# A change to a kernel

A Trainium2 kernel in Tile for eight cores. Each change is traced through the code before it is run; then its result is given, and at the end why.

## The inputs

From the reference program:

~~~python
kernel_name = 'mk_perceiver_d1_seqx_r4_7af662'
~~~

The reference program's inputs, by name, type and shape, before any split over the cores:

~~~text
x: bfloat16 [64, 32, 256]
ctx_1024: bfloat16 [64, 257, 256]
L0_xattn_Wq: bfloat16 [256, 256]
L0_xattn_bq: bfloat16 [256]
L0_xattn_Wk: bfloat16 [256, 256]
L0_xattn_bk: bfloat16 [256]
L0_xattn_Wv: bfloat16 [256, 256]
L0_xattn_bv: bfloat16 [256]
L0_xattn_Wo: bfloat16 [256, 256]
L0_xattn_bo: bfloat16 [256]
L0_attn_ln1_w: bfloat16 [256]
L0_attn_ln2_w: bfloat16 [256]
L0_attn_time_decay: bfloat16 [256]
L0_attn_time_first: bfloat16 [256]
L0_attn_time_mix_k: bfloat16 [256]
L0_attn_time_mix_v: bfloat16 [256]
L0_attn_time_mix_r: bfloat16 [256]
L0_attn_W_key: bfloat16 [256, 256]
L0_attn_W_value: bfloat16 [256, 256]
L0_attn_W_recept: bfloat16 [256, 256]
L0_attn_W_out: bfloat16 [256, 256]
L0_attn_time_mix_k2: bfloat16 [256]
L0_attn_time_mix_r2: bfloat16 [256]
L0_attn_W_key2: bfloat16 [256, 1024]
L0_attn_W_value2: bfloat16 [1024, 256]
L0_attn_W_recept2: bfloat16 [256, 256]
L0_ffn_w_gate: bfloat16 [8, 256]
L0_ffn_W1: bfloat16 [8, 256, 1024]
L0_ffn_b1: bfloat16 [8, 1024]
L0_ffn_W2: bfloat16 [8, 1024, 256]
L0_ffn_b2: bfloat16 [8, 256]
~~~

## The kernel

This version passes the check below.

~~~python
from concourse import bass, mybir
from concourse.masks import make_identity
from concourse.kernels.custom_comms.mesh import tile_mesh_allgather_device
F32 = mybir.dt.float32
BF = mybir.dt.bfloat16
ALU = mybir.AluOpType
ACT = mybir.ActivationFunctionType
AX = mybir.AxisListType
CORES = ("core_a", "core_b", "hbm")
NB, T, C = 8, 32, 256
NK = 257
NE, HID = 8, 1024
E20 = 485165195.40979
EM20 = 2.061153622438558e-09
def input_shard_spec():
    return {"x": (CORES, None, None), "ctx_1024": (CORES, None, None)}
def kernel(tc, ins, outs):
    nc = tc.nc
    V, S, G, PE, SY = nc.vector, nc.scalar, nc.gpsimd, nc.tensor, nc.sync
    x_in = ins["x"][:, :, :].flatten_outer_dims()
    ctx_in = ins["ctx_1024"][:, :, :].flatten_outer_dims()
    out = outs[0][:, :, :].flatten_outer_dims()
    import contextlib
    with contextlib.ExitStack() as es:
        cst = es.enter_context(tc.sbuf_pool(name="cst", bufs=1))
        wk = es.enter_context(tc.sbuf_pool(name="wk", bufs=2))
        ps = es.enter_context(tc.psum_pool(name="ps", bufs=1))
        def ptile(shape, tag, bufs, dt=F32):
            return ps.tile(shape, dt, tag=tag, bufs=bufs, name=tag)
        def pj(shape):
            return ptile(shape, "pj", 2)
        def wT(name):
            t = cst.tile([128, 2, 256], BF, name=name + "_T")
            SY.dma_start_transpose(out=t[:], in_=ins[name][:, :])
            return t
        x_sb = cst.tile([128, 2, C], BF, name="x_sb")
        S.dma_start(out=x_sb[:], in_=x_in.rearrange("(n p) c -> p n c", p=128))
        cT = cst.tile([128, 2, NB * NK + 8], BF, tag="cT", name="cT")
        WkT = wT("L0_xattn_Wk")
        SY.dma_start_transpose(out=cT[:, :, 0:512], in_=ctx_in[0:512, :])
        WqT = wT("L0_xattn_Wq")
        WvT = wT("L0_xattn_Wv")
        SY.dma_start_transpose(out=cT[:, :, 512:1024], in_=ctx_in[512:1024, :])
        ctail = cst.tile([128, 2, 16], BF, name="ctail")
        SY.dma_start_transpose(out=cT[:, :, 1024:1536], in_=ctx_in[1024:1536, :])
        SY.dma_start_transpose(out=cT[:, :, 1536:2048], in_=ctx_in[1536:2048, :])
        SY.dma_start_transpose(out=ctail[:], in_=ctx_in[2040:2056, :])
        WoT = wT("L0_xattn_Wo")
        vnames = ["L0_xattn_bq", "L0_xattn_bv", "L0_attn_ln1_w", "L0_attn_ln2_w",
                  "L0_attn_time_mix_k", "L0_attn_time_mix_v", "L0_attn_time_mix_r",
                  "L0_attn_time_mix_k2", "L0_attn_time_mix_r2",
                  "L0_attn_time_decay", "L0_attn_time_first"]
        nv = len(vnames)
        vrows = cst.tile([2 * nv, 128], BF, name="vrows")
        for i, n in enumerate(vnames):
            S.dma_start(out=vrows[2 * i:2 * i + 2, :], in_=ins[n][:].rearrange("(c p) -> c p", p=128))
        b1rows = cst.tile([64, 128], BF, name="b1rows")
        S.dma_start(out=b1rows[:], in_=ins["L0_ffn_b1"][:, :].rearrange("e (h p) -> (e h) p", p=128))
        gaterow = cst.tile([NE, C], BF, name="gaterow")
        S.dma_start(out=gaterow[:], in_=ins["L0_ffn_w_gate"][:, :])
        bo_b = cst.tile([128, C], BF, name="bo_b")
        S.dma_start(out=bo_b[:], in_=ins["L0_xattn_bo"][:].partition_broadcast(128))
        b2pad = cst.tile([128, C], BF, name="b2pad")
        identf = cst.tile([128, 128], F32, name="identf")
        make_identity(nc, identf[:])
        ident = cst.tile([128, 128], BF, name="ident")
        V.tensor_copy(ident[:], identf[:])
        mask4 = cst.tile([128, 2, 4], F32, name="mask4")
        V.memset(mask4[:], 0.25)
        G.affine_select(out=mask4[:], in_=mask4[:], compare_op=ALU.is_ge, fill=0.0, base=0,
                        pattern=[[-64, 2], [-16, 4]], channel_multiplier=1)
        G.affine_select(out=mask4[:], in_=mask4[:], compare_op=ALU.is_ge, fill=0.0, base=15,
                        pattern=[[64, 2], [16, 4]], channel_multiplier=-1)
        m4 = cst.tile([128, 4], F32, name="m4")
        V.tensor_tensor(m4[:], mask4[:, 0, :], mask4[:, 1, :], ALU.add)
        rowm = cst.tile([128, 2], F32, name="rowm")
        V.memset(rowm[:], 0.0)
        V.memset(rowm[0:64, 0:1], 1.0)
        V.memset(rowm[64:128, 1:2], 1.0)
        nhalf = cst.tile([128, 2], F32, name="nhalf")
        V.memset(nhalf[:], -0.5)
        ones_bf = cst.tile([128, 128], BF, name="ones_bf")
        V.memset(ones_bf[:], 1.0)
        Vb = cst.tile([128, NB, 3, 16, 17], BF, name="Vb")
        G.memset(Vb[:], 1.0)
        V.memset(b2pad[:], 0.0)
        S.dma_start(out=b2pad[0:NE, :], in_=ins["L0_ffn_b2"][:, :])
        wr = {}
        for n in ["L0_attn_W_key", "L0_attn_W_value", "L0_attn_W_recept", "L0_attn_W_out",
                  "L0_attn_W_key2", "L0_attn_W_recept2", "L0_attn_W_value2"]:
            k, m = ins[n].shape
            t = cst.tile([128, k // 128, m], BF, name=n + "_sb")
            G.dma_start(out=t[:], in_=ins[n][:, :].rearrange("(c p) m -> p c m", p=128))
            wr[n] = t
        W1s, W2s = [], []
        for e in range(NE):
            t = cst.tile([128, 2, HID], BF, name=f"W1_{e}")
            G.dma_start(out=t[:], in_=ins["L0_ffn_W1"][e, :, :].rearrange("(c p) m -> p c m", p=128))
            W1s.append(t)
            t = cst.tile([128, 8, C], BF, name=f"W2_{e}")
            G.dma_start(out=t[:], in_=ins["L0_ffn_W2"][e, :, :].rearrange("(c p) m -> p c m", p=128))
            W2s.append(t)
        def ln_stats(src_ap, tag):
            st = wk.tile([128, 6], F32, tag=tag + "st", name=tag + "st")
            V.bn_stats(st[:], src_ap)
            mv = wk.tile([128, 2], F32, tag=tag + "mv", name=tag + "mv")
            V.bn_aggr(mv[:], st[:])
            return mv
        def rpow(var_ap, eps, tag, n=1):
            a = wk.tile([128, n], F32, tag=tag + "a", name=tag + "a")
            V.tensor_scalar(a[:], var_ap, eps, None, ALU.add)
            r = wk.tile([128, n], F32, tag=tag + "r", name=tag + "r")
            G.tensor_tensor(r[:], a[:], nhalf[:, 0:n], ALU.pow)
            return r
        tp = ptile([128, 2 * nv], "tr", 1, BF)
        PE.transpose(tp[:, 0:2 * nv], vrows[:], ident[0:2 * nv, 0:2 * nv])
        vec = cst.tile([128, nv, 2], F32, name="vec")
        V.tensor_copy(vec[:].rearrange("p a b -> p (a b)"), tp[:, 0:2 * nv])
        vi = {n: i for i, n in enumerate(vnames)}
        def vcol(n, c):
            return vec[:, vi[n], c:c + 1]
        xn = cst.tile([128, 2, C], BF, name="xn")
        for n in range(2):
            mv = ln_stats(x_sb[:, n, :], "x")
            rs = rpow(mv[:, 1:2], 1e-5, "x")
            V.tensor_scalar(xn[:, n, :], x_sb[:, n, :], mv[:, 0:1], rs[:], ALU.subtract, ALU.mult)
        xnT = cst.tile([128, 2, 256], BF, name="xnT")
        tp = ptile([128, 2, 256], "tr", 1, BF)
        for c in range(2):
            for n in range(2):
                PE.transpose(tp[:, c, n * 128:(n + 1) * 128], xn[:, n, c * 128:(c + 1) * 128], ident[:])
        V.tensor_copy(xnT[:], tp[:])
        qps = pj([128, 2, 256])
        for h in range(2):
            for c in range(2):
                PE.matmul(qps[:, h, :], WqT[:, c, h * 128:(h + 1) * 128], xnT[:, c, :], start=c == 0, stop=c == 1)
        QT = cst.tile([128, 2, 256], BF, name="QT")
        for h in range(2):
            V.tensor_scalar(QT[:, h, :], qps[:, h, :], vcol("L0_xattn_bq", h), None, ALU.add)
        Qm = cst.tile([128, 2, NB, 4, T], BF, name="Qm")
        for j in range(4):
            V.tensor_scalar(Qm[:, :, :, j, :], QT[:].rearrange("p h (b t) -> p h b t", t=T), m4[:, j:j + 1], None, ALU.mult)
        V.tensor_copy(cT[:, :, 2048:2056], ctail[:, :, 8:16])
        bvb = cst.tile([128, 2, 128], BF, name="bvb")
        for c in range(2):
            V.tensor_scalar(bvb[:, c, :], ones_bf[:], vcol("L0_xattn_bv", c), None, ALU.mult)
        cps = pj([128, C])
        for c in range(2):
            PE.matmul(cps[:], bvb[:, c, :], WoT[:, c, :], start=c == 0, stop=c == 1)
        cb = cst.tile([128, C], F32, name="cb")
        V.tensor_tensor(cb[:], cps[:], bo_b[:], ALU.add)
        xres = cst.tile([128, 2, C], F32, name="xres")
        for n in range(2):
            G.tensor_tensor(xres[:, n, :], x_sb[:, n, :], cb[:], ALU.add)
        klp = pj([128, 2, 8])
        clast = cT[:, :, NK - 1::NK]
        for h in range(2):
            for c in range(2):
                PE.matmul(klp[:, h, :], WkT[:, c, h * 128:(h + 1) * 128], clast[:, c, :], start=c == 0, stop=c == 1)
        KLm = cst.tile([128, 2, 8, 2], BF, name="KLm")
        for g in range(2):
            V.tensor_scalar(KLm[:, :, :, g], klp[:], rowm[:, g:g + 1], None, ALU.mult)
        slp = pj([128, NB, 2, 2])
        for b in range(NB):
            for h in range(2):
                PE.matmul(slp[:, b, :, h], Qm[:, h, b, :, :].rearrange("p j t -> p (j t)"), KLm[:, h, b, :], start=True, stop=True)
        SLn = cst.tile([128, NB, 4], F32, name="SLn")
        V.tensor_scalar(SLn[:], slp[:].rearrange("p b g h -> p b (g h)"), -1.0, None, ALU.mult)
        onem = cst.tile([128, nv, 2], F32, name="onem")
        V.tensor_scalar(onem[:], vec[:], -1.0, 1.0, ALU.mult, ALU.add)
        RS1 = (1.0 + 1e-6) ** -0.5
        def mixw(wname, lnname, mixname, scale):
            w = wr[wname]
            m = w.shape[2]
            r = cst.tile([128, 2, 2, m], BF, name=wname + "_mx")
            for c in range(2):
                for s in range(2):
                    a = (vec if s == 0 else onem)[:, vi[mixname], c:c + 1]
                    f = wk.tile([128, 1], F32, tag="mixf", bufs=4, name="mixf")
                    V.tensor_scalar(f[:], a, vcol(lnname, c), scale, ALU.mult, ALU.mult)
                    V.tensor_scalar(r[:, c, s, :], w[:, c, :], f[:], None, ALU.mult)
            return r
        Wkm = mixw("L0_attn_W_key", "L0_attn_ln1_w", "L0_attn_time_mix_k", RS1)
        Wvm = mixw("L0_attn_W_value", "L0_attn_ln1_w", "L0_attn_time_mix_v", RS1)
        Wrm = mixw("L0_attn_W_recept", "L0_attn_ln1_w", "L0_attn_time_mix_r", RS1)
        Wk2m = mixw("L0_attn_W_key2", "L0_attn_ln2_w", "L0_attn_time_mix_k2", 1.0)
        Wr2m = mixw("L0_attn_W_recept2", "L0_attn_ln2_w", "L0_attn_time_mix_r2", 1.0)
        ewt = cst.tile([128, 2], F32, name="ewt")
        S.activation(ewt[:], vec[:, vi["L0_attn_time_decay"], :], ACT.Exp)
        V.tensor_scalar(ewt[:], ewt[:], -1.0, -20.0, ALU.mult, ALU.max)
        ew = cst.tile([128, 2], F32, name="ew")
        S.activation(ew[:], ewt[:], ACT.Exp)
        D0 = cst.tile([128, 2, 2, 4, 33], F32, name="D0")
        G.memset(D0[:], 0.0)
        for c in range(2):
            for a in range(2):
                for b in range(4):
                    V.tensor_scalar(D0[:, a, c, b, 1:33], ones_bf[:, 0:32], ew[:, c:c + 1], None, ALU.mult)
        tp = ptile([128, 64], "tr", 1, BF)
        PE.transpose(tp[:, 0:64], b1rows[:], ident[0:64, 0:64])
        b1T = cst.tile([128, 64], F32, name="b1T")
        V.tensor_copy(b1T[:], tp[:, 0:64])
        tp = ptile([128, 2, 8], "tr", 1, BF)
        for c in range(2):
            PE.transpose(tp[:, c, :], gaterow[:, c * 128:(c + 1) * 128], ident[0:8, 0:8])
        gT = cst.tile([128, 2, 8], BF, name="gT")
        V.tensor_copy(gT[:], tp[:])
        x3 = cst.tile([128, 2, C], F32, name="x3")
        xT3 = cst.tile([128, 2, 256], BF, name="xT3")
        cwpad = cst.tile([128, 2, 128], BF, name="cwpad")
        G.memset(cwpad[:], 0.0)
        cwall = cst.tile([128, 2, NE], F32, name="cwall")
        def attn_batch(b):
            KT = wk.tile([128, 2, 256], BF, tag="KT", bufs=2, name="KT")
            kp = pj([128, 2, 256])
            for h in range(2):
                for c in range(2):
                    PE.matmul(kp[:, h, :], WkT[:, c, h * 128:(h + 1) * 128],
                              cT[:, c, NK * b:NK * b + 256], start=c == 0, stop=c == 1)
            S.copy(KT[:], kp[:])
            sp = ptile([128, 2, 2, 256], "S", 2)
            for h in range(2):
                for g in range(2):
                    PE.matmul(sp[:, g, h, :], Qm[64 * g:64 * g + 64, h, b, :, :].rearrange("p j t -> p (j t)"),
                              KT[64 * g:64 * g + 64, h, :], start=True, stop=True)
            mx = wk.tile([128, 4], F32, tag="mx", name="mx")
            V.tensor_reduce(mx[:], sp[:].rearrange("p g h k -> p (g h) k"), AX.X, ALU.max, negate=True)
            nm = wk.tile([128, 4], F32, tag="nm", name="nm")
            V.tensor_tensor(nm[:], mx[:], SLn[:, b, :], ALU.min)
            P = wk.tile([128, 4, 256], BF, tag="P", bufs=3, name="P")
            for h in range(2):
                for g in range(2):
                    i = 2 * g + h
                    S.activation(P[:, i, :], sp[:, g, h, :], ACT.Exp, bias=nm[:, i:i + 1])
            PT = wk.tile([128, 8, 128], BF, tag="PT", bufs=4, name="PT")
            SY.dma_start_transpose(out=PT[:], in_=P[:].rearrange("p a k -> p (a k)"))
            pl = wk.tile([128, 4], F32, tag="pl", name="pl")
            V.tensor_tensor(pl[:], nm[:], SLn[:, b, :], ALU.subtract)
            plb = wk.tile([128, 4], F32, tag="plb", name="plb")
            S.activation(plb[:], pl[:], ACT.Exp)
            D = wk.tile([128, 4, 128], BF, tag="D", bufs=4, name="D")
            G.tensor_tensor(D[:], ident[:].unsqueeze(1).to_broadcast([128, 4, 128]),
                            plb[:].unsqueeze(2).to_broadcast([128, 4, 128]), ALU.mult)
            vp = pj([128, 2, 256])
            for k in range(2):
                for c in range(2):
                    PE.matmul(vp[:, k, :], cT[:, c, NK * b + k * 128:NK * b + k * 128 + 128], WvT[:, c, :],
                              start=c == 0, stop=c == 1)
            for k in range(2):
                V.tensor_copy(Vb[:, b, k, :, 0:16], vp[:, k, :].rearrange("p (h d) -> p h d", d=16))
            vl = pj([128, 256])
            for c in range(2):
                PE.matmul(vl[:], cT[:, c, NK * b + 256:NK * b + 257].to_broadcast([128, 128]), WvT[:, c, :],
                          start=c == 0, stop=c == 1)
            V.tensor_copy(Vb[:, b, 2, :, 0:16], vl[:].rearrange("p (h d) -> p h d", d=16))
            return PT, D
        def pv_group(n, pts):
            pv = ptile([128, 16, 17], "pv", 1)
            for h in range(16):
                hh, g, j = h // 8, (h // 4) % 2, h % 4
                i = 2 * g + hh
                for k in range(3):
                    for b4 in range(4):
                        PT, D = pts[b4]
                        lh = PT[:, 2 * i + k, j * 32:j * 32 + 32] if k < 2 else D[:, i, j * 32:j * 32 + 32]
                        PE.matmul(pv[32 * b4:32 * b4 + 32, h, :], lh, Vb[:, n * 4 + b4, k, h, :],
                                  start=k == 0, stop=k == 2)
            rec = wk.tile([128, 16], F32, tag="rec", name="rec")
            V.reciprocal(rec[:], pv[:, :, 16])
            O = wk.tile([128, C], BF, tag="O", name="O")
            V.tensor_tensor(O[:].rearrange("p (h d) -> p h d", d=16), pv[:, :, 0:16],
                            rec[:].unsqueeze(2).to_broadcast([128, 16, 16]), ALU.mult)
            return O
        def transpose2(src, dst_ap, eng):
            tp = ptile([128, 2, 128], "tr", 1, BF)
            for c in range(2):
                PE.transpose(tp[:, c, :], src[:, c * 128:(c + 1) * 128], ident[:])
            eng(dst_ap, tp[:])
        hTs = []
        for n in range(2):
            a = cst.tile([128, 2, 4, 33], BF, name=f"hT{n}")
            b_ = cst.tile([128, 2, 2, 4, 32], BF, name=f"h2T{n}")
            X = cst.tile([128, 2, 2, 4, 33], F32, name=f"X{n}")
            G.memset(a[:], 0.0)
            G.memset(b_[:], 0.0)
            G.memset(X[:], 0.0)
            hTs.append((a, b_, X))
        def rwkv(n, O):
            hT, h2T, X = hTs[n]
            OT = wk.tile([128, 2, 128], BF, tag="OT", name="OT")
            transpose2(O, OT[:], V.tensor_copy)
            ap = pj([128, C])
            for c in range(2):
                PE.matmul(ap[:], OT[:, c, :], WoT[:, c, :], start=c == 0, stop=c == 1)
            x1 = wk.tile([128, C], F32, tag="x1", bufs=1, name="x1")
            V.tensor_tensor(x1[:], ap[:], xres[:, n, :], ALU.add)
            mv = ln_stats(x1[:], "l1")
            a2 = wk.tile([128, 2], F32, tag="a2", name="a2")
            V.tensor_scalar(a2[:, 0:1], mv[:, 1:2], 1e-5, None, ALU.add)
            V.tensor_scalar(a2[:, 1:2], mv[:, 1:2], 1e-11 / (1.0 + 1e-6), None, ALU.add)
            r2 = wk.tile([128, 2], F32, tag="r2", name="r2")
            G.tensor_tensor(r2[:], a2[:], nhalf[:], ALU.pow)
            h = wk.tile([128, C], BF, tag="h", name="h")
            V.tensor_scalar(h[:], x1[:], mv[:, 0:1], r2[:, 1:2], ALU.subtract, ALU.mult)
            xnl = wk.tile([128, C], F32, tag="xnl", bufs=1, name="xnl")
            V.tensor_scalar(xnl[:], x1[:], mv[:, 0:1], r2[:, 0:1], ALU.subtract, ALU.mult)
            transpose2(h, hT[:, :, :, 1:33], lambda d, s: V.tensor_copy(d, s.rearrange("p c (b t) -> p c b t", t=32)))
            def cur(t, c):
                return t[:, c, :, 1:33]
            def prv(t, c):
                return t[:, c, :, 0:32]
            kv = pj([128, 2, 2, 128])
            for a, W in enumerate((Wkm, Wvm)):
                for m in range(2):
                    for c in range(2):
                        for s, v_ in enumerate((cur, prv)):
                            PE.matmul(kv[:, a, m, :], W[:, c, s, m * 128:(m + 1) * 128], v_(hT, c),
                                      start=c + s == 0, stop=c + s == 2)
            rr = pj([128, 2, 128])
            for m in range(2):
                for c in range(2):
                    for s, v_ in enumerate((cur, prv)):
                        PE.matmul(rr[:, m, :], Wrm[:, c, s, m * 128:(m + 1) * 128], v_(hT, c),
                                  start=c + s == 0, stop=c + s == 2)
            E = wk.tile([128, 2, 2, 128], F32, tag="E", bufs=1, name="E")
            S.activation(E[:, 0, :, :], kv[:, 0, :, :], ACT.Exp)
            for c in range(2):
                S.activation(E[:, 1, c, :], kv[:, 0, c, :], ACT.Exp, bias=vcol("L0_attn_time_first", c))
            ez = wk.tile([128, 2, 128], F32, tag="ez", bufs=1, name="ez")
            S.activation(ez[:], rr[:], ACT.Exp, scale=-1.0)
            r4 = lambda t: t.rearrange("p (b t) -> p b t", t=32)
            for c in range(2):
                V.tensor_scalar(X[:, 1, c, :, 1:33], r4(E[:, 0, c, :]), E20, EM20, ALU.min, ALU.max)
                V.tensor_tensor(X[:, 0, c, :, 1:33], X[:, 1, c, :, 1:33], r4(kv[:, 1, c, :]), ALU.mult)
            V.tensor_scalar(E[:, 1, :, :], E[:, 1, :, :], E20, EM20, ALU.min, ALU.max)
            ev = wk.tile([128, 2, 128], F32, tag="ev", bufs=1, name="ev")
            V.tensor_tensor(ev[:], E[:, 1, :, :], kv[:, 1, :, :], ALU.mult)
            Sc = wk.tile([128, 2, 2, 4, 33], F32, tag="Sc", bufs=1, name="Sc")
            fl = lambda t: t.rearrange("p a c b t -> p (a c b t)")
            V.tensor_tensor_scan(fl(Sc[:]), fl(D0[:]), fl(X[:]), 0.0, ALU.mult, ALU.add)
            num = wk.tile([128, 2, 128], F32, tag="num", bufs=1, name="num")
            den = wk.tile([128, 2, 128], F32, tag="den", bufs=1, name="den")
            for c in range(2):
                V.scalar_tensor_tensor(r4(den[:, c, :]), Sc[:, 1, c, :, 0:32], 1e-8, r4(E[:, 1, c, :]), ALU.add, ALU.add)
                V.tensor_tensor(r4(num[:, c, :]), Sc[:, 0, c, :, 0:32], r4(ev[:, c, :]), ALU.add)
            V.tensor_scalar(ez[:], ez[:], 2.0 ** 29, 1.0, ALU.min, ALU.add)
            V.tensor_tensor(den[:], den[:], ez[:], ALU.mult)
            S.activation(den[:], den[:], ACT.Ln)
            S.activation(den[:], den[:], ACT.Exp, scale=-1.0)
            y = wk.tile([128, 2, 128], BF, tag="y", name="y")
            V.tensor_tensor(y[:], num[:], den[:], ALU.mult)
            op = pj([128, C])
            for c in range(2):
                PE.matmul(op[:], y[:, c, :], wr["L0_attn_W_out"][:, c, :], start=c == 0, stop=c == 1)
            x2 = wk.tile([128, C], F32, tag="x2", bufs=1, name="x2")
            V.tensor_tensor(x2[:], op[:], xnl[:], ALU.add)
            xx = wk.tile([128, C], F32, tag="xx", bufs=1, name="xx")
            G.tensor_tensor(xx[:], x1[:], x2[:], ALU.add)
            sq = wk.tile([128, C], F32, tag="sq", bufs=1, name="sq")
            ss = wk.tile([128, 1], F32, tag="ss", name="ss")
            S.activation(sq[:], x2[:], ACT.Square, scale=1.0 / 16.0, accum_out=ss[:])
            rs2 = rpow(ss[:], 1e-6, "l2")
            h2 = wk.tile([128, C], BF, tag="h2", name="h2")
            V.tensor_scalar(h2[:], x2[:], rs2[:], None, ALU.mult)
            def put2(d, s):
                s4 = s.rearrange("p c (b t) -> p c b t", t=32)
                V.tensor_copy(d[:, 0], s4)
                S.copy(d[:, 1, :, :, 1:32], s4[:, :, :, 0:31])
            transpose2(h2, h2T[:], put2)
            def h2v(s, c):
                return h2T[:, s, c, :, :].rearrange("p b t -> p (b t)")
            k2 = wk.tile([128, 8, 128], BF, tag="k2", name="k2")
            for u in range(2):
                kp = pj([128, 4, 128])
                for q in range(4):
                    ht = u * 4 + q
                    for c in range(2):
                        for s in range(2):
                            PE.matmul(kp[:, q, :], Wk2m[:, c, s, ht * 128:(ht + 1) * 128], h2v(s, c),
                                      start=c + s == 0, stop=c + s == 2)
                rl = wk.tile([128, 4, 128], BF, tag="rl", name="rl")
                S.activation(rl[:], kp[:], ACT.Relu)
                V.tensor_tensor(k2[:, u * 4:u * 4 + 4, :], rl[:], rl[:], ALU.mult)
            zp = pj([128, C])
            i = 0
            for c in range(2):
                for s in range(2):
                    PE.matmul(zp[:], h2v(s, c), Wr2m[:, c, s, :], start=i == 0, stop=i == 3)
                    i += 1
            z = wk.tile([128, C], F32, tag="z", bufs=1, name="z")
            S.activation(z[:], zp[:], ACT.Exp, scale=-1.0)
            V.tensor_scalar(z[:], z[:], 2.0 ** 60, 1.0, ALU.min, ALU.add)
            S.activation(z[:], z[:], ACT.Ln)
            S.activation(z[:], z[:], ACT.Exp, scale=-1.0)
            vp = pj([128, C])
            for ht in range(8):
                PE.matmul(vp[:], k2[:, ht, :], wr["L0_attn_W_value2"][:, ht, :], start=ht == 0, stop=ht == 7)
            V.tensor_tensor(z[:], vp[:], z[:], ALU.mult)
            V.tensor_tensor(x3[:, n, :], z[:], xx[:], ALU.add)
            mv = ln_stats(x3[:, n, :], "l3")
            rs = rpow(mv[:, 1:2], 1e-5, "l3")
            xb = wk.tile([128, C], BF, tag="xb", name="xb")
            V.tensor_scalar(xb[:], x3[:, n, :], mv[:, 0:1], rs[:], ALU.subtract, ALU.mult)
            transpose2(xb, xT3[:, :, n * 128:(n + 1) * 128], V.tensor_copy)
            lp = pj([128, NE])
            for c in range(2):
                PE.matmul(lp[:], xT3[:, c, n * 128:(n + 1) * 128], gT[:, c, :], start=c == 0, stop=c == 1)
            top = wk.tile([128, 8], F32, tag="top", name="top")
            V.max(top[:], lp[:])
            nt = wk.tile([128, 1], F32, tag="nt", name="nt")
            V.tensor_scalar(nt[:], top[:, 0:1], -1.0, None, ALU.mult)
            ex = wk.tile([128, NE], F32, tag="ex", name="ex")
            es_ = wk.tile([128, 1], F32, tag="es", name="es")
            S.activation(ex[:], lp[:], ACT.Exp, bias=nt[:], accum_out=es_[:])
            V.reciprocal(es_[:], es_[:])
            sel = wk.tile([128, NE], F32, tag="sel", name="sel")
            V.tensor_scalar(sel[:], lp[:], top[:, 1:2], es_[:], ALU.is_ge, ALU.mult)
            V.tensor_tensor(cwall[:, n, :], ex[:], sel[:], ALU.mult)
            cwb = wk.tile([128, NE], BF, tag="cwb", name="cwb")
            V.tensor_copy(cwb[:], cwall[:, n, :])
            tp = ptile([8, 128], "tr", 1, BF)
            PE.transpose(tp[:], cwb[:], ident[:])
            V.tensor_copy(cwpad[0:8, n, :], tp[:])
            bp = pj([128, C])
            PE.matmul(bp[:], cwpad[:, n, :], b2pad[:], start=True, stop=True)
            V.tensor_tensor(x3[:, n, :], bp[:], x3[:, n, :], ALU.add)
        for n in range(2):
            pts = [attn_batch(n * 4 + b4) for b4 in range(4)]
            O = pv_group(n, pts)
            rwkv(n, O)
        ob = cst.tile([128, 2, C], BF, name="ob")
        for e in range(NE):
            h1 = wk.tile([128, 8, 256], BF, tag="h1", bufs=2, name="h1")
            for u in range(2):
                hp = ptile([128, 4, 256], "S", 2)
                for q in range(4):
                    ht = u * 4 + q
                    for c in range(2):
                        PE.matmul(hp[:, q, :], W1s[e][:, c, ht * 128:(ht + 1) * 128], xT3[:, c, :],
                                  start=c == 0, stop=c == 1)
                for q in range(4):
                    ht = u * 4 + q
                    S.activation(h1[:, ht, :], hp[:, q, :], ACT.Gelu, bias=b1T[:, e * 8 + ht:e * 8 + ht + 1])
            yp = pj([128, 2, C])
            for n in range(2):
                for ht in range(8):
                    PE.matmul(yp[:, n, :], h1[:, ht, n * 128:(n + 1) * 128], W2s[e][:, ht, :],
                              start=ht == 0, stop=ht == 7)
            for n in range(2):
                dst = ob if e == NE - 1 else x3
                V.scalar_tensor_tensor(dst[:, n, :], yp[:, n, :], cwall[:, n, e:e + 1], x3[:, n, :], ALU.mult, ALU.add)
        every = cst.tile([128, 8, 2 * C], BF, tag="cT", name="every")
        tile_mesh_allgather_device(tc, every[:], ob[:].rearrange("p n c -> p (n c)"), "R p f -> S p R f",
                                   replica_groups=[list(range(8))])
        SY.dma_start(out=out.rearrange("(r n p) c -> p r n c", r=8, p=128),
                     in_=every[:].rearrange("p r (n c) -> p r n c", n=2))
~~~

## The check

Each version is built for the chip and then run in the instruction-level simulator with its race detector on. The run must end, and the outputs must be finite and agree with the reference within bounds. A version can fail by a data race, a semaphore race, a deadlock, NaN or inf, wrong values, a read of memory that it has not written, or a refusal by the build. The simulator fills memory that was never written with NaN and refuses most reads of bytes that still belong to an earlier tile. Tile gives a tile its slot at its first write; tiles of one tag take their slots in the order in which the code first writes them, while other ready work may be reordered; a deadlock over slots is found when the kernel is built.

## Change 1, to the kernel above

~~~diff
--- before.py
+++ after.py
@@ -29,38 +29,28 @@
             return ps.tile(shape, dt, tag=tag, bufs=bufs, name=tag)
         def pj(shape):
             return ptile(shape, "pj", 2)
-        def wT(name):
-            t = cst.tile([128, 2, 256], BF, name=name + "_T")
-            SY.dma_start_transpose(out=t[:], in_=ins[name][:, :])
-            return t
+        preload = S.preload_act_table_set("natural_log_exp_and_others")
         x_sb = cst.tile([128, 2, C], BF, name="x_sb")
         S.dma_start(out=x_sb[:], in_=x_in.rearrange("(n p) c -> p n c", p=128))
         cT = cst.tile([128, 2, NB * NK + 8], BF, tag="cT", name="cT")
-        WkT = wT("L0_xattn_Wk")
+        ctail = cst.tile([128, 2, 16], BF, name="ctail")
         SY.dma_start_transpose(out=cT[:, :, 0:512], in_=ctx_in[0:512, :])
-        WqT = wT("L0_xattn_Wq")
-        WvT = wT("L0_xattn_Wv")
         SY.dma_start_transpose(out=cT[:, :, 512:1024], in_=ctx_in[512:1024, :])
-        ctail = cst.tile([128, 2, 16], BF, name="ctail")
-        SY.dma_start_transpose(out=cT[:, :, 1024:1536], in_=ctx_in[1024:1536, :])
-        SY.dma_start_transpose(out=cT[:, :, 1536:2048], in_=ctx_in[1536:2048, :])
-        SY.dma_start_transpose(out=ctail[:], in_=ctx_in[2040:2056, :])
-        WoT = wT("L0_xattn_Wo")
-        vnames = ["L0_xattn_bq", "L0_xattn_bv", "L0_attn_ln1_w", "L0_attn_ln2_w",
+        SY.dma_start_transpose(out=cT[:, :, 1024:2048], in_=ctx_in[1024:2048, :])
+        last_sy = [SY.dma_start_transpose(out=ctail[:], in_=ctx_in[2040:2056, :])]
+        def wload(eng, name):
+            t = wk.tile([128, 2, C], BF, tag="wld", bufs=4, name=name + "_ld")
+            eng.dma_start(out=t[:], in_=ins[name][:, :].rearrange("(o p) c -> p o c", p=128))
+            return t
+        Wk_ld = wload(S, "L0_xattn_Wk")
+        Wq_ld = wload(S, "L0_xattn_Wq")
+        Wv_ld = wload(S, "L0_xattn_Wv")
+        vnames = ["L0_xattn_bv", "L0_attn_ln1_w", "L0_attn_ln2_w",
                   "L0_attn_time_mix_k", "L0_attn_time_mix_v", "L0_attn_time_mix_r",
                   "L0_attn_time_mix_k2", "L0_attn_time_mix_r2",
                   "L0_attn_time_decay", "L0_attn_time_first"]
         nv = len(vnames)
         vrows = cst.tile([2 * nv, 128], BF, name="vrows")
-        for i, n in enumerate(vnames):
-            S.dma_start(out=vrows[2 * i:2 * i + 2, :], in_=ins[n][:].rearrange("(c p) -> c p", p=128))
-        b1rows = cst.tile([64, 128], BF, name="b1rows")
-        S.dma_start(out=b1rows[:], in_=ins["L0_ffn_b1"][:, :].rearrange("e (h p) -> (e h) p", p=128))
-        gaterow = cst.tile([NE, C], BF, name="gaterow")
-        S.dma_start(out=gaterow[:], in_=ins["L0_ffn_w_gate"][:, :])
-        bo_b = cst.tile([128, C], BF, name="bo_b")
-        S.dma_start(out=bo_b[:], in_=ins["L0_xattn_bo"][:].partition_broadcast(128))
-        b2pad = cst.tile([128, C], BF, name="b2pad")
         identf = cst.tile([128, 128], F32, name="identf")
         make_identity(nc, identf[:])
         ident = cst.tile([128, 128], BF, name="ident")
@@ -79,27 +69,59 @@
         V.memset(rowm[64:128, 1:2], 1.0)
         nhalf = cst.tile([128, 2], F32, name="nhalf")
         V.memset(nhalf[:], -0.5)
+        epsc = cst.tile([128, 1], F32, name="epsc")
+        V.memset(epsc[:], 1e-5)
         ones_bf = cst.tile([128, 128], BF, name="ones_bf")
         V.memset(ones_bf[:], 1.0)
-        Vb = cst.tile([128, NB, 3, 16, 17], BF, name="Vb")
-        G.memset(Vb[:], 1.0)
+        Vb = cst.tile([128, NB, 2, 16, 17], BF, name="Vb")
+        V.memset(Vb[:, :, :, :, 16:17], 1.0)
+        hsel = cst.tile([128, 2, 2, 4], F32, name="hsel")
+        hacc = cst.tile([128, 2, 2], F32, name="hacc")
+        V.memset(hacc[:], 0.0)
+        for r in range(4):
+            G.affine_select(out=hacc[:], in_=hacc[:], compare_op=ALU.not_equal, fill=1.0, base=-32 * r,
+                            pattern=[[-1, 2], [-2, 2]], channel_multiplier=1)
+        V.tensor_copy(hsel[:], hacc[:].unsqueeze(3).to_broadcast([128, 2, 2, 4]))
+        b2pad = cst.tile([128, C], BF, name="b2pad")
         V.memset(b2pad[:], 0.0)
-        S.dma_start(out=b2pad[0:NE, :], in_=ins["L0_ffn_b2"][:, :])
+        bqrow = cst.tile([2, 128], BF, name="bqrow")
+        G.dma_start(out=bqrow[:], in_=ins["L0_xattn_bq"][:].rearrange("(c p) -> c p", p=128))
+        for i, n in enumerate(vnames):
+            G.dma_start(out=vrows[2 * i:2 * i + 2, :], in_=ins[n][:].rearrange("(c p) -> c p", p=128))
+        Wo_ld = wload(G, "L0_xattn_Wo")
+        bo_b = cst.tile([128, C], BF, name="bo_b")
+        G.dma_start(out=bo_b[:], in_=ins["L0_xattn_bo"][:].partition_broadcast(128))
         wr = {}
         for n in ["L0_attn_W_key", "L0_attn_W_value", "L0_attn_W_recept", "L0_attn_W_out",
                   "L0_attn_W_key2", "L0_attn_W_recept2", "L0_attn_W_value2"]:
             k, m = ins[n].shape
-            t = cst.tile([128, k // 128, m], BF, name=n + "_sb")
+            if n == "L0_attn_W_key2":
+                t = wk.tile([128, k // 128, m], BF, tag="h1", bufs=2, name="key2raw")
+            else:
+                t = cst.tile([128, k // 128, m], BF, name=n + "_sb")
             G.dma_start(out=t[:], in_=ins[n][:, :].rearrange("(c p) m -> p c m", p=128))
             wr[n] = t
+        gaterow = cst.tile([NE, C], BF, name="gaterow")
+        G.dma_start(out=gaterow[:], in_=ins["L0_ffn_w_gate"][:, :])
+        b1rows = cst.tile([64, 128], BF, name="b1rows")
+        G.dma_start(out=b1rows[:], in_=ins["L0_ffn_b1"][:, :].rearrange("e (h p) -> (e h) p", p=128))
+        G.dma_start(out=b2pad[0:NE, :], in_=ins["L0_ffn_b2"][:, :])
         W1s, W2s = [], []
-        for e in range(NE):
+        def load_expert(e):
             t = cst.tile([128, 2, HID], BF, name=f"W1_{e}")
-            G.dma_start(out=t[:], in_=ins["L0_ffn_W1"][e, :, :].rearrange("(c p) m -> p c m", p=128))
+            SY.dma_start(out=t[:], in_=ins["L0_ffn_W1"][e, :, :].rearrange("(c p) m -> p c m", p=128))
             W1s.append(t)
             t = cst.tile([128, 8, C], BF, name=f"W2_{e}")
-            G.dma_start(out=t[:], in_=ins["L0_ffn_W2"][e, :, :].rearrange("(c p) m -> p c m", p=128))
+            last_sy[0] = SY.dma_start(out=t[:], in_=ins["L0_ffn_W2"][e, :, :].rearrange("(c p) m -> p c m", p=128))
             W2s.append(t)
+        def wT(ld, eng, name):
+            t = cst.tile([128, 2, 256], BF, name=name + "_T")
+            tp = ptile([128, 2, 256], "tr", 1, BF)
+            for c in range(2):
+                for o in range(2):
+                    PE.transpose(tp[:, c, o * 128:(o + 1) * 128], ld[:, o, c * 128:(c + 1) * 128], ident[:])
+            eng(t[:], tp[:])
+            return t
         def ln_stats(src_ap, tag):
             st = wk.tile([128, 6], F32, tag=tag + "st", name=tag + "st")
             V.bn_stats(st[:], src_ap)
@@ -112,17 +134,19 @@
             r = wk.tile([128, n], F32, tag=tag + "r", name=tag + "r")
             G.tensor_tensor(r[:], a[:], nhalf[:, 0:n], ALU.pow)
             return r
-        tp = ptile([128, 2 * nv], "tr", 1, BF)
-        PE.transpose(tp[:, 0:2 * nv], vrows[:], ident[0:2 * nv, 0:2 * nv])
-        vec = cst.tile([128, nv, 2], F32, name="vec")
-        V.tensor_copy(vec[:].rearrange("p a b -> p (a b)"), tp[:, 0:2 * nv])
-        vi = {n: i for i, n in enumerate(vnames)}
-        def vcol(n, c):
-            return vec[:, vi[n], c:c + 1]
+        WkT = wT(Wk_ld, V.tensor_copy, "Wk")
+        WqT = wT(Wq_ld, S.copy, "Wq")
+        WvT = wT(Wv_ld, V.tensor_copy, "Wv")
+        tp = ptile([128, 2], "tr", 1, BF)
+        PE.transpose(tp[:], bqrow[:], ident[0:2, 0:2])
+        bqT = cst.tile([128, 2], F32, name="bqT")
+        V.tensor_copy(bqT[:], tp[:])
         xn = cst.tile([128, 2, C], BF, name="xn")
         for n in range(2):
             mv = ln_stats(x_sb[:, n, :], "x")
-            rs = rpow(mv[:, 1:2], 1e-5, "x")
+            rs = wk.tile([128, 1], F32, tag="xrs", name="xrs")
+            S.activation(rs[:], mv[:, 1:2], ACT.Ln, bias=epsc[:])
+            S.activation(rs[:], rs[:], ACT.Exp, scale=-0.5)
             V.tensor_scalar(xn[:, n, :], x_sb[:, n, :], mv[:, 0:1], rs[:], ALU.subtract, ALU.mult)
         xnT = cst.tile([128, 2, 256], BF, name="xnT")
         tp = ptile([128, 2, 256], "tr", 1, BF)
@@ -136,11 +160,115 @@
                 PE.matmul(qps[:, h, :], WqT[:, c, h * 128:(h + 1) * 128], xnT[:, c, :], start=c == 0, stop=c == 1)
         QT = cst.tile([128, 2, 256], BF, name="QT")
         for h in range(2):
-            V.tensor_scalar(QT[:, h, :], qps[:, h, :], vcol("L0_xattn_bq", h), None, ALU.add)
+            V.tensor_scalar(QT[:, h, :], qps[:, h, :], bqT[:, h:h + 1], None, ALU.add)
         Qm = cst.tile([128, 2, NB, 4, T], BF, name="Qm")
         for j in range(4):
             V.tensor_scalar(Qm[:, :, :, j, :], QT[:].rearrange("p h (b t) -> p h b t", t=T), m4[:, j:j + 1], None, ALU.mult)
         V.tensor_copy(cT[:, :, 2048:2056], ctail[:, :, 8:16])
+        klp = pj([128, 2, 8])
+        clast = cT[:, :, NK - 1::NK]
+        for h in range(2):
+            for c in range(2):
+                PE.matmul(klp[:, h, :], WkT[:, c, h * 128:(h + 1) * 128], clast[:, c, :], start=c == 0, stop=c == 1)
+        KLm = cst.tile([128, 2, 8, 2], BF, name="KLm")
+        for g in range(2):
+            V.tensor_scalar(KLm[:, :, :, g], klp[:], rowm[:, g:g + 1], None, ALU.mult)
+        slp = pj([128, NB, 2, 2])
+        for b in range(NB):
+            for h in range(2):
+                PE.matmul(slp[:, b, :, h], Qm[:, h, b, :, :].rearrange("p j t -> p (j t)"), KLm[:, h, b, :], start=True, stop=True)
+        SLn = cst.tile([128, NB, 4], F32, name="SLn")
+        V.tensor_scalar(SLn[:], slp[:].rearrange("p b g h -> p b (g h)"), -1.0, None, ALU.mult)
+        clx = cst.tile([128, 2, 8, 32], BF, name="clx")
+        V.tensor_copy(clx[:], clast.unsqueeze(3).to_broadcast([128, 2, 8, 32]))
+        VL = cst.tile([128, 2, 16, 17], BF, name="VL")
+        for n in range(2):
+            vlp = pj([128, C])
+            for c in range(2):
+                PE.matmul(vlp[:], clx[:, c, 4 * n:4 * n + 4, :].rearrange("p b r -> p (b r)"), WvT[:, c, :],
+                          start=c == 0, stop=c == 1)
+            hv = hsel[:].rearrange("p a g j -> p (a g j)")
+            V.tensor_tensor(VL[:, n, :, 0:16], vlp[:].rearrange("p (h d) -> p h d", d=16),
+                            hv.unsqueeze(2).to_broadcast([128, 16, 16]), ALU.mult)
+            V.tensor_copy(VL[:, n, :, 16], hv)
+        nmall = cst.tile([128, NB, 4], F32, name="nmall")
+        plz = cst.tile([128, 2, 4, 32], BF, name="plz")
+        V.memset(plz[:], 0.0)
+        def attn_batch(b):
+            KT = wk.tile([128, 2, 256], BF, tag="KT", bufs=2, name="KT")
+            kp = pj([128, 2, 256])
+            for h in range(2):
+                for c in range(2):
+                    PE.matmul(kp[:, h, :], WkT[:, c, h * 128:(h + 1) * 128],
+                              cT[:, c, NK * b:NK * b + 256], start=c == 0, stop=c == 1)
+            S.copy(KT[:], kp[:])
+            sp = ptile([128, 2, 2, 256], "S", 2)
+            for h in range(2):
+                for g in range(2):
+                    PE.matmul(sp[:, g, h, :], Qm[64 * g:64 * g + 64, h, b, :, :].rearrange("p j t -> p (j t)"),
+                              KT[64 * g:64 * g + 64, h, :], start=True, stop=True)
+            mx = wk.tile([128, 4], F32, tag="mx", name="mx")
+            V.tensor_reduce(mx[:], sp[:].rearrange("p g h k -> p (g h) k"), AX.X, ALU.max, negate=True)
+            V.tensor_tensor(nmall[:, b, :], mx[:], SLn[:, b, :], ALU.min)
+            P = wk.tile([128, 4, 256], BF, tag="P", bufs=3, name="P")
+            for h in range(2):
+                for g in range(2):
+                    i = 2 * g + h
+                    S.activation(P[:, i, :], sp[:, g, h, :], ACT.Exp, bias=nmall[:, b, i:i + 1])
+            PT = wk.tile([128, 8, 128], BF, tag="PT", bufs=8, name="PT")
+            with tc.issue_after(last_sy[0].ins):
+                last_sy[0] = SY.dma_start_transpose(out=PT[:], in_=P[:].rearrange("p a k -> p (a k)"))
+            vp = pj([128, 2, 256])
+            for k in range(2):
+                for c in range(2):
+                    PE.matmul(vp[:, k, :], cT[:, c, NK * b + k * 128:NK * b + k * 128 + 128], WvT[:, c, :],
+                              start=c == 0, stop=c == 1)
+            V.tensor_copy(Vb[:, b, :, :, 0:16], vp[:].rearrange("p k (h d) -> p k h d", d=16))
+            return PT
+        def pv_group(n, pts):
+            pl = wk.tile([128, 4, 4], F32, tag="pl", name="pl")
+            V.tensor_tensor(pl[:], nmall[:, 4 * n:4 * n + 4, :], SLn[:, 4 * n:4 * n + 4, :], ALU.subtract)
+            S.activation(plz[:, n, :, 0:4], pl[:], ACT.Exp)
+            tp = ptile([128, 128], "tr", 1, BF)
+            PE.transpose(tp[:], plz[:, n, :, :].rearrange("p b r -> p (b r)"), ident[:])
+            plT = wk.tile([128, 128], BF, tag="plT", name="plT")
+            V.tensor_copy(plT[:], tp[:])
+            pv = ptile([128, 16, 17], "pv", 1)
+            for h in range(16):
+                hh, g, j = h // 8, (h // 4) % 2, h % 4
+                i = 2 * g + hh
+                for k in range(2):
+                    for b4 in range(4):
+                        PE.matmul(pv[32 * b4:32 * b4 + 32, h, :], pts[b4][:, 2 * i + k, j * 32:j * 32 + 32],
+                                  Vb[:, n * 4 + b4, k, h, :], start=h + k == 0, stop=False)
+            for j in range(4):
+                for b4 in range(4):
+                    r = slice(32 * b4, 32 * b4 + 32)
+                    PE.matmul(pv[r, j:16:4, :], plT[r, j * 32:j * 32 + 32], VL[r, n, j:16:4, :], start=False, stop=j == 3)
+            rec = wk.tile([128, 16], F32, tag="rec", name="rec")
+            V.reciprocal(rec[:], pv[:, :, 16])
+            O = wk.tile([128, C], BF, tag="O", name="O")
+            V.tensor_tensor(O[:].rearrange("p (h d) -> p h d", d=16), pv[:, :, 0:16],
+                            rec[:].unsqueeze(2).to_broadcast([128, 16, 16]), ALU.mult)
+            return O
+        def transpose2(src, dst_ap, eng):
+            tp = ptile([128, 2, 128], "tr", 1, BF)
+            for c in range(2):
+                PE.transpose(tp[:, c, :], src[:, c * 128:(c + 1) * 128], ident[:])
+            eng(dst_ap, tp[:])
+        pts = []
+        for b in range(NB):
+            pts.append(attn_batch(b))
+            with tc.issue_after(last_sy[0].ins):
+                load_expert(b)
+        tp = ptile([128, 2 * nv], "tr", 1, BF)
+        PE.transpose(tp[:, 0:2 * nv], vrows[:], ident[0:2 * nv, 0:2 * nv])
+        vec = cst.tile([128, nv, 2], F32, name="vec")
+        V.tensor_copy(vec[:].rearrange("p a b -> p (a b)"), tp[:, 0:2 * nv])
+        vi = {n: i for i, n in enumerate(vnames)}
+        def vcol(n, c):
+            return vec[:, vi[n], c:c + 1]
+        WoT = wT(Wo_ld, V.tensor_copy, "Wo")
         bvb = cst.tile([128, 2, 128], BF, name="bvb")
         for c in range(2):
             V.tensor_scalar(bvb[:, c, :], ones_bf[:], vcol("L0_xattn_bv", c), None, ALU.mult)
@@ -152,20 +280,6 @@
         xres = cst.tile([128, 2, C], F32, name="xres")
         for n in range(2):
             G.tensor_tensor(xres[:, n, :], x_sb[:, n, :], cb[:], ALU.add)
-        klp = pj([128, 2, 8])
-        clast = cT[:, :, NK - 1::NK]
-        for h in range(2):
-            for c in range(2):
-                PE.matmul(klp[:, h, :], WkT[:, c, h * 128:(h + 1) * 128], clast[:, c, :], start=c == 0, stop=c == 1)
-        KLm = cst.tile([128, 2, 8, 2], BF, name="KLm")
-        for g in range(2):
-            V.tensor_scalar(KLm[:, :, :, g], klp[:], rowm[:, g:g + 1], None, ALU.mult)
-        slp = pj([128, NB, 2, 2])
-        for b in range(NB):
-            for h in range(2):
-                PE.matmul(slp[:, b, :, h], Qm[:, h, b, :, :].rearrange("p j t -> p (j t)"), KLm[:, h, b, :], start=True, stop=True)
-        SLn = cst.tile([128, NB, 4], F32, name="SLn")
-        V.tensor_scalar(SLn[:], slp[:].rearrange("p b g h -> p b (g h)"), -1.0, None, ALU.mult)
         onem = cst.tile([128, nv, 2], F32, name="onem")
         V.tensor_scalar(onem[:], vec[:], -1.0, 1.0, ALU.mult, ALU.add)
         RS1 = (1.0 + 1e-6) ** -0.5
@@ -178,7 +292,7 @@
                     a = (vec if s == 0 else onem)[:, vi[mixname], c:c + 1]
                     f = wk.tile([128, 1], F32, tag="mixf", bufs=4, name="mixf")
                     V.tensor_scalar(f[:], a, vcol(lnname, c), scale, ALU.mult, ALU.mult)
-                    V.tensor_scalar(r[:, c, s, :], w[:, c, :], f[:], None, ALU.mult)
+                    G.tensor_scalar(r[:, c, s, :], w[:, c, :], f[:], None, ALU.mult)
             return r
         Wkm = mixw("L0_attn_W_key", "L0_attn_ln1_w", "L0_attn_time_mix_k", RS1)
         Wvm = mixw("L0_attn_W_value", "L0_attn_ln1_w", "L0_attn_time_mix_v", RS1)
@@ -195,7 +309,7 @@
         for c in range(2):
             for a in range(2):
                 for b in range(4):
-                    V.tensor_scalar(D0[:, a, c, b, 1:33], ones_bf[:, 0:32], ew[:, c:c + 1], None, ALU.mult)
+                    G.tensor_scalar(D0[:, a, c, b, 1:33], ones_bf[:, 0:32], ew[:, c:c + 1], None, ALU.mult)
         tp = ptile([128, 64], "tr", 1, BF)
         PE.transpose(tp[:, 0:64], b1rows[:], ident[0:64, 0:64])
         b1T = cst.tile([128, 64], F32, name="b1T")
@@ -210,72 +324,6 @@
         cwpad = cst.tile([128, 2, 128], BF, name="cwpad")
         G.memset(cwpad[:], 0.0)
         cwall = cst.tile([128, 2, NE], F32, name="cwall")
-        def attn_batch(b):
-            KT = wk.tile([128, 2, 256], BF, tag="KT", bufs=2, name="KT")
-            kp = pj([128, 2, 256])
-            for h in range(2):
-                for c in range(2):
-                    PE.matmul(kp[:, h, :], WkT[:, c, h * 128:(h + 1) * 128],
-                              cT[:, c, NK * b:NK * b + 256], start=c == 0, stop=c == 1)
-            S.copy(KT[:], kp[:])
-            sp = ptile([128, 2, 2, 256], "S", 2)
-            for h in range(2):
-                for g in range(2):
-                    PE.matmul(sp[:, g, h, :], Qm[64 * g:64 * g + 64, h, b, :, :].rearrange("p j t -> p (j t)"),
-                              KT[64 * g:64 * g + 64, h, :], start=True, stop=True)
-            mx = wk.tile([128, 4], F32, tag="mx", name="mx")
-            V.tensor_reduce(mx[:], sp[:].rearrange("p g h k -> p (g h) k"), AX.X, ALU.max, negate=True)
-            nm = wk.tile([128, 4], F32, tag="nm", name="nm")
-            V.tensor_tensor(nm[:], mx[:], SLn[:, b, :], ALU.min)
-            P = wk.tile([128, 4, 256], BF, tag="P", bufs=3, name="P")
-            for h in range(2):
-                for g in range(2):
-                    i = 2 * g + h
-                    S.activation(P[:, i, :], sp[:, g, h, :], ACT.Exp, bias=nm[:, i:i + 1])
-            PT = wk.tile([128, 8, 128], BF, tag="PT", bufs=4, name="PT")
-            SY.dma_start_transpose(out=PT[:], in_=P[:].rearrange("p a k -> p (a k)"))
-            pl = wk.tile([128, 4], F32, tag="pl", name="pl")
-            V.tensor_tensor(pl[:], nm[:], SLn[:, b, :], ALU.subtract)
-            plb = wk.tile([128, 4], F32, tag="plb", name="plb")
-            S.activation(plb[:], pl[:], ACT.Exp)
-            D = wk.tile([128, 4, 128], BF, tag="D", bufs=4, name="D")
-            G.tensor_tensor(D[:], ident[:].unsqueeze(1).to_broadcast([128, 4, 128]),
-                            plb[:].unsqueeze(2).to_broadcast([128, 4, 128]), ALU.mult)
-            vp = pj([128, 2, 256])
-            for k in range(2):
-                for c in range(2):
-                    PE.matmul(vp[:, k, :], cT[:, c, NK * b + k * 128:NK * b + k * 128 + 128], WvT[:, c, :],
-                              start=c == 0, stop=c == 1)
-            for k in range(2):
-                V.tensor_copy(Vb[:, b, k, :, 0:16], vp[:, k, :].rearrange("p (h d) -> p h d", d=16))
-            vl = pj([128, 256])
-            for c in range(2):
-                PE.matmul(vl[:], cT[:, c, NK * b + 256:NK * b + 257].to_broadcast([128, 128]), WvT[:, c, :],
-                          start=c == 0, stop=c == 1)
-            V.tensor_copy(Vb[:, b, 2, :, 0:16], vl[:].rearrange("p (h d) -> p h d", d=16))
-            return PT, D
-        def pv_group(n, pts):
-            pv = ptile([128, 16, 17], "pv", 1)
-            for h in range(16):
-                hh, g, j = h // 8, (h // 4) % 2, h % 4
-                i = 2 * g + hh
-                for k in range(3):
-                    for b4 in range(4):
-                        PT, D = pts[b4]
-                        lh = PT[:, 2 * i + k, j * 32:j * 32 + 32] if k < 2 else D[:, i, j * 32:j * 32 + 32]
-                        PE.matmul(pv[32 * b4:32 * b4 + 32, h, :], lh, Vb[:, n * 4 + b4, k, h, :],
-                                  start=k == 0, stop=k == 2)
-            rec = wk.tile([128, 16], F32, tag="rec", name="rec")
-            V.reciprocal(rec[:], pv[:, :, 16])
-            O = wk.tile([128, C], BF, tag="O", name="O")
-            V.tensor_tensor(O[:].rearrange("p (h d) -> p h d", d=16), pv[:, :, 0:16],
-                            rec[:].unsqueeze(2).to_broadcast([128, 16, 16]), ALU.mult)
-            return O
-        def transpose2(src, dst_ap, eng):
-            tp = ptile([128, 2, 128], "tr", 1, BF)
-            for c in range(2):
-                PE.transpose(tp[:, c, :], src[:, c * 128:(c + 1) * 128], ident[:])
-            eng(dst_ap, tp[:])
         hTs = []
         for n in range(2):
             a = cst.tile([128, 2, 4, 33], BF, name=f"hT{n}")
@@ -287,9 +335,11 @@
             hTs.append((a, b_, X))
         def rwkv(n, O):
             hT, h2T, X = hTs[n]
+            def pr(shape):
+                return ptile(shape, "pv", 1) if n == 0 else pj(shape)
             OT = wk.tile([128, 2, 128], BF, tag="OT", name="OT")
             transpose2(O, OT[:], V.tensor_copy)
-            ap = pj([128, C])
+            ap = pr([128, C])
             for c in range(2):
                 PE.matmul(ap[:], OT[:, c, :], WoT[:, c, :], start=c == 0, stop=c == 1)
             x1 = wk.tile([128, C], F32, tag="x1", bufs=1, name="x1")
@@ -309,14 +359,14 @@
                 return t[:, c, :, 1:33]
             def prv(t, c):
                 return t[:, c, :, 0:32]
-            kv = pj([128, 2, 2, 128])
+            kv = pr([128, 2, 2, 128])
             for a, W in enumerate((Wkm, Wvm)):
                 for m in range(2):
                     for c in range(2):
                         for s, v_ in enumerate((cur, prv)):
                             PE.matmul(kv[:, a, m, :], W[:, c, s, m * 128:(m + 1) * 128], v_(hT, c),
                                       start=c + s == 0, stop=c + s == 2)
-            rr = pj([128, 2, 128])
+            rr = ptile([128, 2, 128], "tr", 1)
             for m in range(2):
                 for c in range(2):
                     for s, v_ in enumerate((cur, prv)):
@@ -349,7 +399,7 @@
             S.activation(den[:], den[:], ACT.Exp, scale=-1.0)
             y = wk.tile([128, 2, 128], BF, tag="y", name="y")
             V.tensor_tensor(y[:], num[:], den[:], ALU.mult)
-            op = pj([128, C])
+            op = pr([128, C])
             for c in range(2):
                 PE.matmul(op[:], y[:, c, :], wr["L0_attn_W_out"][:, c, :], start=c == 0, stop=c == 1)
             x2 = wk.tile([128, C], F32, tag="x2", bufs=1, name="x2")
@@ -371,7 +421,7 @@
                 return h2T[:, s, c, :, :].rearrange("p b t -> p (b t)")
             k2 = wk.tile([128, 8, 128], BF, tag="k2", name="k2")
             for u in range(2):
-                kp = pj([128, 4, 128])
+                kp = ptile([128, 4, 128], "pv" if n == 0 else "pj", 1 if n == 0 else 2)
                 for q in range(4):
                     ht = u * 4 + q
                     for c in range(2):
@@ -381,7 +431,7 @@
                 rl = wk.tile([128, 4, 128], BF, tag="rl", name="rl")
                 S.activation(rl[:], kp[:], ACT.Relu)
                 V.tensor_tensor(k2[:, u * 4:u * 4 + 4, :], rl[:], rl[:], ALU.mult)
-            zp = pj([128, C])
+            zp = ptile([128, C], "tr", 1)
             i = 0
             for c in range(2):
                 for s in range(2):
@@ -392,7 +442,7 @@
             V.tensor_scalar(z[:], z[:], 2.0 ** 60, 1.0, ALU.min, ALU.add)
             S.activation(z[:], z[:], ACT.Ln)
             S.activation(z[:], z[:], ACT.Exp, scale=-1.0)
-            vp = pj([128, C])
+            vp = pr([128, C])
             for ht in range(8):
                 PE.matmul(vp[:], k2[:, ht, :], wr["L0_attn_W_value2"][:, ht, :], start=ht == 0, stop=ht == 7)
             V.tensor_tensor(z[:], vp[:], z[:], ALU.mult)
@@ -402,7 +452,7 @@
             xb = wk.tile([128, C], BF, tag="xb", name="xb")
             V.tensor_scalar(xb[:], x3[:, n, :], mv[:, 0:1], rs[:], ALU.subtract, ALU.mult)
             transpose2(xb, xT3[:, :, n * 128:(n + 1) * 128], V.tensor_copy)
-            lp = pj([128, NE])
+            lp = pr([128, NE])
             for c in range(2):
                 PE.matmul(lp[:], xT3[:, c, n * 128:(n + 1) * 128], gT[:, c, :], start=c == 0, stop=c == 1)
             top = wk.tile([128, 8], F32, tag="top", name="top")
@@ -421,12 +471,11 @@
             tp = ptile([8, 128], "tr", 1, BF)
             PE.transpose(tp[:], cwb[:], ident[:])
             V.tensor_copy(cwpad[0:8, n, :], tp[:])
-            bp = pj([128, C])
+            bp = pr([128, C])
             PE.matmul(bp[:], cwpad[:, n, :], b2pad[:], start=True, stop=True)
             V.tensor_tensor(x3[:, n, :], bp[:], x3[:, n, :], ALU.add)
         for n in range(2):
-            pts = [attn_batch(n * 4 + b4) for b4 in range(4)]
-            O = pv_group(n, pts)
+            O = pv_group(n, pts[4 * n:4 * n + 4])
             rwkv(n, O)
         ob = cst.tile([128, 2, C], BF, name="ob")
         for e in range(NE):
~~~

### Trace

1. Hunks in order.
   - Head: `preload_act_table_set`; SY keeps only the cT and ctail transposes; Wk/Wq/Wv/Wo go to plain loads in tag "wld" (bufs 4); vnames drops bq (nv 10).
   - Constants: epsc, hsel/hacc; Vb has 2 slabs instead of 3; small loads move to G; key2 raw goes into tag "h1"; experts become `load_expert` on SY; `wT` uses PE through "tr".
   - LayerNorm of x: Ln then Exp replaces pow; bqT is new.
   - Attention moves up with clx, VL, nmall, plz; PT bufs 8; `issue_after` on SY; `pv_group` adds the last key through a K=32 matmul.
   - vec, WoT, cb and xres follow attention; the mixw and D0 products move to G.
   - rwkv: for n=0 the "pj" tiles go to "pv"; rr and zp go to "tr".

2. Weight transposes. `ld[p,o,c]` holds W[128o+p, c]. `PE.transpose(tp[:, c, o*128:(o+1)*128], ld[:, o, c*128:...])` gives tp[q,c,128o+p] = W[128o+p, 128c+q], which is the layout the DMA transpose gave. The tp is bf16, like its input and identity. Four "wld" tiles fill four slots, so no load waits on another tile's release. bqrow [2,128] becomes [128,2], an even count of 2-byte elements.

3. Names moved. `vcol` and `vec` are now defined after the attention loop. attn_batch uses WkT, Qm, SLn, nmall, Vb, WvT, cT; none of these needs vec. QT now takes `bqT[:, h:h + 1]`, written from tp just before. `rwkv`, `mixw` and bvb come after vec. `vrows` has 20 rows and all ten pairs are loaded. WoT is defined before cps. The cT ranges 0:512, 512:1024, 1024:2048 and 2048:2056 (from ctail) cover all 2056 columns read; clast ends at 256+7*257=2055.

4. LayerNorm. `Ln(var + epsc)` then `Exp(scale=-0.5)` is (var+1e-5)^-0.5. epsc is memset by V. Both functions are in the natural_log_exp set according to the Trainium skill's ScalarE activation LUT page. The preload's own body is not printed.

5. Do the hsel rows agree with the transposed plz? affine_select value is p - 32r - a - 2g; where it is zero the fill 1.0 goes in. So hacc[32r+a+2g, a, g] = 1, the rest 0. For r=0: partitions 0..3 hit (0,0), (1,0), (0,1), (1,1). The head index is (a g j) = 8a+4g+j, and `i = 2 * g + hh` equals a+2g. plz[q,n,b4,i] transposes to row 32*b4+i, column q. Rows 4..31 of each block come from the memset of plz. Hence row sets match.

6. Last-key product. clx repeats each last column 32 times, so vlp rows 32*b4..+31 hold V of batch 4n+b4. VL masks it by hsel and puts the mask in column 16. For j, b4: K=32, M=32, N=4*17=68. The sum over rows picks exp(pl[q, i(h)]) times V_last[h], with q in j*32..+31, and `pv[r, j:16:4, :]` are the four heads with h%4=j. First trip j=0: heads 0,4,8,12; middle j=2: 2,6,10,14; last j=3: 3,7,11,15. The values and the denominator agree with the former D product. The order of pl, "(g h)" = 2g+h, agrees with SLn.

7. Is the single start enough? For b4=0, h=0, k=0 start clears the bits of the bank in quadrant 0. h=0,k=1 adds. h=1,k=0 at columns 17..33 finds clear bits and overwrites; k=1 adds; so to h=15. The strided matmuls then add on set bits. The PSUM page allows precisely this: first_mm only on the first matmul in a bank and quadrant, later groups on disjoint columns. Each b4 owns one quadrant and has its own start.

8. Could a start=False matmul go ahead of its start? plT may be ready before PT, but its output overlaps every head's earlier writes, which orders it after them. Heads of one b4 need the same PT and the same Vb copy, so readiness is equal and code order stands. The missing stop on j<3 has no effect on the data.

9. Different row tiles in one bank? plT[r] and VL[r] start at 32*b4, so row tile b4 writes column tile b4: four diagonal tiles into one bank. AWS's text speaks of row tiles and a bank without exception, and sp is laid out with one bank per g. The measured collision on the PSUM page, though, is for one bank and quadrant. Here quadrant b4 is only ever reached from row tile b4, and preceding K=128 matmuls use all rows. No shared bank × quadrant exists. This remains the riskiest access.

10. PSUM space: pj 2, tr 1, S 2×4 KiB = 4, pv 1: 8 banks. The largest pv tile, kv or kp, is 2048 bytes.

11. Slot cycles in "pv" with one slot: pv(0), ap, kv, op, kp, kp, vp, lp, bp, pv(1). kv's last readers are X and ev, before y and op. kp u=0 is read by Relu before u=1. lp is read by max, Exp and is_ge, all before cwb and bp. In "tr": rr is read by ez before the h2 transpose; zp is read by z before the xb transpose. Each release depends only on earlier code. No cycle.

12. SY chain: PT0 behind ctail, W1_0 and W2_0 behind PT0, PT1 behind W2_0, up to W2_7. Expert loads go into fresh cst tiles and wait for no slot. P has 3 slots: P3 waits for PT0's read, already issued. PT has 8 slots for 8 tiles, so pv_group need not release any. Transposes all sit on SY.

13. "h1": key2raw slot 0 (4096 bytes, same as h1), h1 of e=0 slot 1, e=1 slot 0 after mixw has read key2raw. Nothing else reads `wr["L0_attn_W_key2"]`.

14. SBUF, with 32-byte padding. cst: experts 65536, mixed weights 16384, raw weights 9216, Vb 8704, cT 8256, hT/h2T/X 7360, four transposed weights 4096, Qm 4096, the rest 21632: 145280. wk: PT 16384, h1 8192, P 6144, wld 4096, k2 4096, the rest 26880: 65792. Total 211072 against 212992 (208 KiB): 1920 bytes free. Any SBUF inside the allgather helper is not printed.

15. Engine legality: G.tensor_scalar in mixw and D0 reads SBUF only. VL takes one PSUM input. `Vb[:, :, :, :, 16:17]` is one step of 17 across 256 elements. b2pad's memset precedes its DMA on the same tile. Vb's 0:16 columns are written per batch before pv_group.

16. Weighing: no certain fault. The riskiest new access is the diagonal `pv[r, j:16:4, :]` write, closed by `r = slice(32 * b4, 32 * b4 + 32)`, which ties row tile to quadrant. Next is space, 1920 bytes under the limit. The forecast is that the version passes.

Verdict before the run: it passes the check (chance of passing: 75 in 100).

### Result

The version passed the check.

## Why change 1 passed

A near version was refused by the build:

~~~text
ValueError: Not enough space for pool "wk" with 64.25 kb per partition, max_allocated=0 in MemoryType.SB. There was 61.96875 kb per partition left
Pool allocated at kernel.py:33
~~~

From that version to this one:

~~~diff
--- before.py
+++ after.py
@@ -96,5 +96,8 @@
                   "L0_attn_W_key2", "L0_attn_W_recept2", "L0_attn_W_value2"]:
             k, m = ins[n].shape
-            t = cst.tile([128, k // 128, m], BF, name=n + "_sb")
+            if n == "L0_attn_W_key2":
+                t = wk.tile([128, k // 128, m], BF, tag="h1", bufs=2, name="key2raw")
+            else:
+                t = cst.tile([128, k // 128, m], BF, name=n + "_sb")
             G.dma_start(out=t[:], in_=ins[n][:, :].rearrange("(c p) m -> p c m", p=128))
             wr[n] = t
@@ -238,9 +241,9 @@
                     for b4 in range(4):
                         PE.matmul(pv[32 * b4:32 * b4 + 32, h, :], pts[b4][:, 2 * i + k, j * 32:j * 32 + 32],
-                                  Vb[:, n * 4 + b4, k, h, :], start=k == 0, stop=False)
+                                  Vb[:, n * 4 + b4, k, h, :], start=h + k == 0, stop=False)
             for j in range(4):
                 for b4 in range(4):
                     r = slice(32 * b4, 32 * b4 + 32)
-                    PE.matmul(pv[r, j:16:4, :], plT[r, j * 32:j * 32 + 32], VL[r, n, j:16:4, :], start=False, stop=True)
+                    PE.matmul(pv[r, j:16:4, :], plT[r, j * 32:j * 32 + 32], VL[r, n, j:16:4, :], start=False, stop=j == 3)
             rec = wk.tile([128, 16], F32, tag="rec", name="rec")
             V.reciprocal(rec[:], pv[:, :, 16])
~~~

Two of the places that carry the pass are these. The first is space. The near version kept the raw `L0_attn_W_key2` in `cst`, and the build stopped: pool "wk" needed 64.25 kb with 61.96875 kb left, 2.28125 kb short. The raw weight is 2*1024 bf16, 4096 bytes per partition. In `tag="h1", bufs=2` it uses a 4096-byte slot that `h1` already had, so `wk` stays at 64.25 kb while `cst` gives back 4 kb: 65.96875 kb is left, 1.71875 kb more than needed. The rule is the message's own: a pool must fit what is left.

The second is the single start. The PSUM page says `first_mm` clears the bits of the whole 2 KiB bank in each quadrant written, and that a matmul without it overwrites where the bit is clear. By that rule, with the near version's `start=k==0`, the starts of the later heads would clear the bits of heads 0 to 14, and on a chip the closing `start=False` matmuls with `plT` would overwrite those heads' sums. The near version's build was refused first, so this was not run. `start=h + k == 0` clears once per quadrant; later heads use disjoint columns, so they overwrite once and then add.

On a chip. No chip run of this version is shown, and a pass in the simulator leaves that open.

The trace in hindsight. The forecast was right. Steps 7 and 14 decided it: the bit rule for `pv` and the byte sum. The 65792 bytes for `wk` equal the message's 64.25 kb, and the `cst` items recount to 145280.

Step 14 is false in "1920 bytes free": the message's 61.96875 kb plus 4 kb, less 64.25 kb, leaves 1760 bytes; 160 bytes of the assumed 208 KiB are not available to `wk`. Step 16 repeats the wrong 1920.

Step 8 is false in that the output of one `plT` matmul "overlaps every head's earlier writes": `pv[r, j:16:4, :]` covers four heads, and only the four values of j together reach all sixteen. It also rested partly on a guess that equal readiness keeps code order among the heads. Step 9 weighed the measured quadrant rule against AWS's wider wording on row tiles; the pass shows only that the checker accepts the layout. Step 14 left the allgather helper's space open; the passing build settles it.

To carry over. When a column group of a shared PSUM bank and quadrant gets a later `start=False` term, check that no other group's start there comes between its first matmul and that term; here only the first matmul there starts. When tiles are added to a nearly full SBUF, sum the pools in bytes and see which slots a short-lived tile can share.
